# A change to a kernel

A Trainium2 kernel in raw Bass. Each change is traced through the code before it is run; then its result is given, and at the end why.

## The inputs

From the reference program:

~~~python
kernel_name = 'mk_gnn_preln_d1_gnn_r64_7d6331'
~~~

The reference program's inputs, by name, type and shape:

~~~text
x: float32 [100000, 128]
src: int32 [25000]
dst: int32 [25000]
edge_attr_20: float32 [25000, 20]
edge_weight: float32 [25000]
L0_gnn_W_in2f: float32 [128, 128]
L0_gnn_W_f1: float32 [20, 128]
L0_gnn_b_f1: float32 [128]
L0_gnn_W_f2: float32 [128, 128]
L0_gnn_b_f2: float32 [128]
L0_gnn_W_o1: float32 [128, 128]
L0_gnn_b_o1: float32 [128]
L0_gnn_W_o2: float32 [128, 128]
L0_gnn_b_o2: float32 [128]
~~~

## The kernel

This version passes the check below. Lines that stand in the diff are not repeated here, as marked.

~~~python
import math
from contextlib import ExitStack
import concourse.bass as bass
from concourse import mybir
F32 = mybir.dt.float32
BF16 = mybir.dt.bfloat16
I32 = mybir.dt.int32
ALU = mybir.AluOpType
ACT = mybir.ActivationFunctionType
P = 128
NODES = 100000
EDGES = 25000
D = 128
RBF = 20
LN_EPS = 1e-5
LN2 = math.log(2.0)
EXP_CAP = 2.0**60
RSQRT_MAGIC = float(0x5F3759DF)
NEWTON = 3
TPC = 4
CHUNK = TPC * P
CHUNKS = -(-EDGES // CHUNK)
TILES = CHUNKS * TPC
GROUP = 7
GROUPS = CHUNKS // GROUP
GT = GROUP * TPC
TAIL = EDGES - (CHUNKS - 1) * CHUNK
ZROWS = 2048
ZBLOCKS = -(-NODES // ZROWS)
DUMP = ZBLOCKS * ZROWS
CLEAR_GROUPS = 1 + (ZBLOCKS - GROUP) // (2 * GROUP)
assert GROUP + 2 * GROUP * (CLEAR_GROUPS - 1) == ZBLOCKS
ROWS = 1024
RPP = ROWS // P
BLOCK = RPP * D
BLOCKS = -(-NODES // ROWS)
HALVES = 2 * BLOCKS
SLOTS = 7
LAG = 2
BGROUP = SLOTS
BGROUPS = BLOCKS // BGROUP
HGROUP = 2 * BGROUP
assert CHUNKS == GROUP * GROUPS and BLOCKS == BGROUP * BGROUPS and ROWS == 2 * TPC * P
def gnn_layer(nc, x, src, dst, edge_attr, edge_weight, w_in2f, w_f1, b_f1, w_f2, b_f2, w_o1, b_o1, w_o2, b_o2, out):
    agg = nc.dram_tensor("agg", (DUMP + CHUNK, D), F32, kind="Internal").ap()
    src_padded = nc.dram_tensor("src_padded", (CHUNKS, CHUNK), I32, kind="Internal").ap()
    with ExitStack() as ctx:
        def sb(name, shape, dt=F32):
            return ctx.enter_context(nc.sbuf_tensor(name, shape, dt))
        def ps(name):
            return ctx.enter_context(nc.psum_tensor(name, [P, CHUNK], F32))
        def sem(name):
            return ctx.enter_context(nc.semaphore(name))
        rows_io = sb("rows_io", [P, TILES * D])
        agg_in_sb = rows_io[:, 0 : SLOTS * BLOCK].rearrange("p (k f) -> p k f", k=SLOTS)
        x_sb = sb("x_sb", [P, SLOTS, BLOCK])
        feats = sb("feats", [P, CHUNKS, TPC * RBF])
        src_all = sb("src_all", [P, GROUP, CHUNK], I32)
        dst_idx = sb("dst_idx", [P, TILES], I32)
        agg_idx = sb("agg_idx", [P, TILES], I32)
# ... lines 61 to 71 stand in the diff
        ln_b = sb("ln_b", [P, GT])
        rsq = sb("rsq", [P, GT])
        h = sb("h", [P, CHUNK])
        hT = sb("hT", [P, CHUNK])
        g = sb("g", [P, CHUNK])
        feat_in = sb("feat_in", [P, TPC * RBF])
        featT = sb("featT", [TPC * RBF, P])
        soft1 = sb("soft1", [P, CHUNK])
        act1 = sb("act1", [P, CHUNK])
        msg = sb("msg", [P, CHUNK])
        pairs = [sb(f"pairs{j}", [P, CHUNK - j * P]) for j in range(TPC)]
# ... lines 83 to 89 stand in the diff
        w2 = sb("w2", [P, D])
        wo1 = sb("wo1", [P, D])
        wo2 = sb("wo2", [P, D])
        half = sb("half", [P, 1])
        b1 = sb("b1", [P, 1])
# ... lines 95 to 116 stand in the diff
        s_src = sem("s_src")
        s_pad = sem("s_pad")
        s_wts = sem("s_wts")
        s_par = sem("s_par")
        s_bias = sem("s_bias")
        s_feat = sem("s_feat")
        s_zero = sem("s_zero")
        s_ident = sem("s_ident")
        s_iota = sem("s_iota")
        s_prep = sem("s_prep")
# ... lines 127 to 133 stand in the diff
        stored = [sem(f"stored{k}") for k in range(SLOTS)]
        bn_done = sem("bn_done")
        ln_step = sem("ln_step")
        h_done = sem("h_done")
        hT_ps = sem("hT_ps")
        hT_sb = sem("hT_sb")
        g_ps = sem("g_ps")
        g_sb = sem("g_sb")
        feat_sb = sem("feat_sb")
        fT_ps = sem("fT_ps")
        fT_sb = sem("fT_sb")
        a1_ps = sem("a1_ps")
        exp1 = sem("exp1")
        cap1 = sem("cap1")
        log1 = sem("log1")
# ... lines 149 to 155 stand in the diff
        aggT_ps = sem("aggT_ps")
        aggT_sb = sem("aggT_sb")
        z2_ps = sem("z2_ps")
        exp2 = sem("exp2")
        cap2 = sem("cap2")
        log2 = sem("log2")
# ... lines 162 to 167 stand in the diff
        def block_rows(ap, m):
            at = min(m * ROWS, NODES - ROWS) if isinstance(m, int) else m * ROWS
            return ap[bass.ds(at, ROWS), :].rearrange("(p r) d -> p (r d)", p=P)
        full = CHUNKS - 1
        full_edges = full * CHUNK
        @block.sync
        def _(sp):
            def load_rows(tile, v, s):
                sp.dma_start(tile[0:full, :], v[0:full_edges].rearrange("(n i) -> n i", i=CHUNK)).then_inc(s, 16)
                sp.dma_start(tile[full:CHUNKS, 0:TAIL], v[full_edges:EDGES].rearrange("(n i) -> n i", n=1)).then_inc(s, 16)
            sp.wait_ge(s_init, 1)
            load_rows(dst_rows, dst, s_dst)
            sp.wait_ge(s_init, 2)
            load_rows(src_rows, src, s_src)
            sp.wait_ge(s_init, 3)
# ... lines 183 to 189 stand in the diff
            sp.wait_ge(s_init, 5)
            for i in range(TPC):
                sp.dma_start(w1_at[i * RBF : (i + 1) * RBF, i, :], w_f1[:, :]).then_inc(s_par, 16)
# ... lines 193 to 199 stand in the diff
                sp.dma_start(src_all[:, c, :], src_padded[bass.ds(n, 1), :].to_broadcast([P, CHUNK])).then_inc(src_in[c], 16)
            for c in range(GROUP):
                load_src(c, c)
            sp.wait_ge(s_init, 6)
            def clear(zb):
                sp.dma_start(agg[bass.ds(zb * ZROWS, ZROWS), :].rearrange("(p r) d -> p (r d)", p=P), zeros).then_inc(s_zero, 16)
            dump = agg[DUMP : DUMP + CHUNK, :].rearrange("(p r) d -> p (r d)", p=P)
            sp.dma_start(dump, x_sb[:, 0, 0:CHUNK]).then_inc(s_zero, 16)
            for zb in range(GROUP):
                clear(zb)
# ... lines 210 to 216 stand in the diff
            with sp.Fori(1, CLEAR_GROUPS) as group:
                next_src(group, 2)
            with sp.Fori(CLEAR_GROUPS, GROUPS) as group:
                next_src(group, 0)
            def load_x(m, k):
                sp.dma_start(x_sb[:, k, :], block_rows(x, m)).then_inc(x_in[k], 16)
# ... lines 223 to 229 stand in the diff
            for m in range(SLOTS - LAG):
                load_agg(m, m)
            def turn(group, first=False, last=False):
                for k in range(BGROUP):
                    m = group * BGROUP + k
                    sp.wait_ge(added, 2 * m + 2)
                    if last and k == BGROUP - 1:
                        sp.wait_ge(stored[k - 1], 16 * BGROUPS)
                    sp.dma_start(block_rows(out, m), x_sb[:, k, :]).then_inc(stored[k], 16)
                    back = k - LAG
                    if back >= 0:
                        sp.wait_ge(stored[back], group * 16 + 16)
                    elif not first:
                        sp.wait_ge(stored[back % BGROUP], group * 16)
                    if not (last and back >= 0):
                        load_x(m + SLOTS - LAG, back % BGROUP)
                        load_agg(m + SLOTS - LAG, back % BGROUP)
            turn(0, first=True)
            with sp.Fori(1, BGROUPS - 1) as group:
                turn(group)
            turn(BGROUPS - 1, last=True)
            for k in range(BGROUP - LAG, BGROUP):
                sp.wait_ge(stored[k], 16 * BGROUPS)
# ... lines 253 to 262 stand in the diff
            for t in range(TILES):
                chunk = t // TPC
                c = chunk % GROUP
                if t % TPC == 0 and chunk >= GROUP:
                    gp.wait_ge(gathered[c], 16 * TPC * (chunk // GROUP))
                gp.indirect_dma_start(
                    rows_io[:, t * D : (t + 1) * D], None, x[:, :], bass.IndirectOffsetOnAxis(dst_idx[:, t : t + 1], 0)
                ).then_inc(gathered[c], 16)
            gp.wait_ge(s_zero, 16 * (ZBLOCKS + 1))
            for t in range(TILES):
# ... lines 273 to 285 stand in the diff
                act.activation(feat_in[:, :], feats[:, bass.ds(n, 1), :].rearrange("q n k -> q (n k)"), ACT.Copy).then_inc(feat_sb, 1)
            def evac_featT(n):
                act.wait_ge(fT_ps, n + 1)
                act.activation(featT[:, :], ps_fT, ACT.Copy).then_inc(fT_sb, 1)
            def exp_1(n):
                act.wait_ge(a1_ps, n + 1)
                act.activation(soft1[:, :], ps_a1[:, :], ACT.Exp, bias=b1[:, :]).then_inc(exp1, 1)
            def log_1(n):
                act.wait_ge(cap1, n + 1)
                act.activation(soft1[:, :], soft1[:, :], ACT.Ln, bias=half[:, :], scale=0.5).then_inc(log1, 1)
            def evac_hT(n):
                act.wait_ge(hT_ps, n + 1)
                act.activation(hT[:, :], ps_hT[:, :], ACT.Copy).then_inc(hT_sb, 1)
            def evac_g(n, first=False):
                if not first:
# ... lines 301 to 310 stand in the diff
                    copy_feats(n + 2)
                if ahead >= 1:
                    exp_1(n + 1)
            act.preload_act_table_set("natural_log_exp_and_others")
            act.wait_ge(s_feat, 32)
            act.wait_ge(s_init, 7)
            act.wait_ge(s_bias, 64)
            copy_feats(0)
            evac_featT(0)
            copy_feats(1)
            exp_1(0)
            step(0, first=True)
            with act.Fori(1, CHUNKS - 2) as n:
# ... lines 324 to 329 stand in the diff
                    act.activation(soft2[u % 2][:, :], soft2[u % 2][:, :], ACT.Ln, bias=half[:, :], scale=0.5).then_inc(log2, 1)
                if out_of & 1:
                    act.wait_ge(aggT_ps, b + 1)
                    act.activation(aggT[u % 2][:, :], ps_aggT[u % 2][:, :], ACT.Copy).then_inc(aggT_sb, 1)
                if out_of & 2:
                    act.wait_ge(z2_ps, b)
                    k = (u - 1) % 2
                    act.activation(soft2[k][:, :], ps_z2[k][:, :], ACT.Exp, bias=bo1[:, :]).then_inc(exp2, 1)
            for u in range(HGROUP):
                half_block(u, u, (1, 3)[u] if u < 2 else 7)
            with act.Fori(1, BGROUPS) as group:
                for u in range(HGROUP):
                    half_block(group * HGROUP + u, u, 7)
            half_block(HALVES, 0, 6)
            half_block(HALVES + 1, 1, 4)
        @block.tensor
        def _(pe):
            def transpose_feats(n):
                pe.wait_ge(feat_sb, n + 1)
                pe.transpose(ps_fT, feat_in[:, :], ident[:, :]).then_inc(fT_ps, 1)
            def filter_1(n, first=False):
                if not first:
                    pe.wait_ge(act1_sb, n)
                pe.wait_ge(fT_sb, n + 1)
# ... lines 354 to 371 stand in the diff
                    tr = pe.transpose(ps_hT[:, j * P : (j + 1) * P], h[:, j * P : (j + 1) * P], ident[:, :])
                tr.then_inc(hT_ps, 1)
            def in2f(n, first=False):
# ... lines 375 to 391 stand in the diff
                transpose_h(n)
                in2f(n, first)
# ... lines 394 to 402 stand in the diff
                else:
                    pe.wait_ge(s_wts, 32)
                for j in range(TPC):
# ... lines 406 to 412 stand in the diff
            step(0, first=True)
            step(1, second=True)
            with pe.Fori(2, CHUNKS - 1) as n:
                step(n)
            step(CHUNKS - 1, ahead=False)
            sum_pairs(CHUNKS - 1)
            def half_block(b, u, group, parts=7, early=False):
                if parts & 1:
                    k = u // 2
                    if u % 2 == 0:
                        pe.wait_ge(agg_in[k], group * 16 + 16)
                    for j in range(TPC):
                        at = (u % 2 * TPC + j) * D
                        tr = pe.transpose(ps_aggT[u % 2][:, j * P : (j + 1) * P], agg_in_sb[:, k, at : at + D], ident[:, :])
                    tr.then_inc(aggT_ps, 1)
                if parts & 4:
                    k = (u - 3) % 2
# ... lines 430 to 436 stand in the diff
                    pe.matmul(ps_z2[k][:, :], wo1[:, :], aggT[k][:, :], start=True, stop=True).then_inc(z2_ps, 1)
            pe.wait_ge(msgs_ready, CHUNKS)
            for u in range(HGROUP):
                half_block(u, u, 0, 1 if u < 1 else 3 if u < 3 else 7, early=u < 5)
            with pe.Fori(1, BGROUPS) as group:
                for u in range(HGROUP):
                    half_block(group * HGROUP + u, u, group)
            half_block(HALVES, 0, None, 6)
            half_block(HALVES + 1, 1, None, 4)
            half_block(HALVES + 2, 2, None, 4)
        @block.vector
        def _(dve):
            dve.memset(dst_rows, 0).then_inc(s_init, 1)
            dve.memset(src_rows, DUMP + CHUNK - 1).then_inc(s_init, 1)
            dve.memset(weight_rows[:, :], 0.0).then_inc(s_init, 1)
            dve.memset(w1_at[:, :, :], 0.0).then_inc(s_init, 1)
            dve.memset(feats[:, full, :], 0.0).then_inc(s_init, 1)
            dve.memset(zeros, 0.0).then_inc(s_init, 1)
            dve.memset(half[:, :], 0.5).then_inc(s_init, 1)
            mine = 0
            def own(instruction):
                nonlocal mine
                mine += 1
                instruction.then_inc(s_mine, 1)
                dve.wait_ge(s_mine, mine)
            def columns(table, bank):
                return dve.tensor_copy(table.rearrange("p (n j) -> p n j", j=TPC), bank[:, 0:TILES].rearrange("p (j n) -> p n j", j=TPC))
            dve.wait_ge(s_dst, 32)
            dve.tensor_copy(dst_rows_f[0:CHUNKS, :], dst_rows[0:CHUNKS, :]).then_inc(s_prep, 1)
# ... lines 466 to 497 stand in the diff
                for j in range(TPC):
                    bn = dve.bn_stats(stats[:, c * TPC + j, :], rows_io[:, tile_cols(n * TPC + j)])
                bn.then_inc(bn_done, 1)
            LN_STEPS = 12 + 3 * NEWTON
            def finish_stats(group):
                k = 0
                def then(instruction):
                    nonlocal k
                    k += 1
                    instruction.then_inc(ln_step, 1)
                    dve.wait_ge(ln_step, group * LN_STEPS + k)
                mean0, mean1, m20, m21 = (stats[:, :, i] for i in (1, 4, 2, 5))
                dve.wait_ge(bn_done, (group + 1) * GROUP)
                then(dve.tensor_tensor(mean[:, :], mean0, mean1, ALU.add))
                then(dve.tensor_tensor(ln_a[:, :], mean0, mean1, ALU.subtract))
                then(dve.tensor_tensor(var[:, :], m20, m21, ALU.add))
                then(dve.tensor_scalar(mean[:, :], mean[:, :], 0.5, None, ALU.mult))
                then(dve.scalar_tensor_tensor(ln_a[:, :], ln_a[:, :], 0.25, ln_a[:, :], ALU.mult, ALU.mult))
                then(dve.tensor_scalar(var[:, :], var[:, :], 1.0 / D, LN_EPS, ALU.mult, ALU.add))
                then(dve.tensor_tensor(var[:, :], var[:, :], ln_a[:, :], ALU.add))
                then(dve.tensor_single_scalar(ln_b[:, :].bitcast(I32), var[:, :].bitcast(I32), 1, ALU.logical_shift_right))
                then(dve.tensor_scalar(rsq[:, :].bitcast(I32), ln_b[:, :].bitcast(I32), -1.0, RSQRT_MAGIC, ALU.mult, ALU.add))
                for _ in range(NEWTON):
                    then(dve.tensor_tensor(ln_a[:, :], rsq[:, :], rsq[:, :], ALU.mult))
# ... lines 522 to 547 stand in the diff
                for j in range(TPC):
                    k, cols = c * TPC + j, slice(j * D, (j + 1) * D)
                    op = dve.scalar_tensor_tensor(msg[:, cols], ps_w[:, cols], scale[:, k : k + 1], g[:, cols], ALU.mult, ALU.mult)
                op.then_inc(msg_sb, 1)
            def centre(n, c):
                for j in range(TPC):
# ... lines 554 to 581 stand in the diff
            for c in range(GROUP):
                step(c, c, 0, first=c == 0)
            finish_stats(1)
            with dve.Fori(1, GROUPS - 1) as group:
                for c in range(GROUP):
                    step(group * GROUP + c, c, group)
# ... lines 588 to 594 stand in the diff
                        dve.wait_ge(o_ps, b - 3)
                    dve.wait_ge(log2, b - 1)
                    k = u % 2
                    dve.scalar_tensor_tensor(act2[k][:, :], ps_z2[k][:, :], bo1_ln2[:, :], soft2[k][:, :], ALU.add, ALU.max).then_inc(act2_sb, 1)
                if parts & 2:
                    dve.wait_ge(exp2, b)
                    k = (u - 1) % 2
                    dve.tensor_scalar(soft2[k][:, :], soft2[k][:, :], EXP_CAP, None, ALU.min).then_inc(cap2, 1)
# ... lines 603 to 609 stand in the diff
            for u in range(1, HGROUP):
                half_block(u, u, 0, 2 if u < 2 else 3 if u < 3 else 7, early=u < 4)
            with dve.Fori(1, BGROUPS) as group:
                for u in range(HGROUP):
                    half_block(group * HGROUP + u, u, group)
            half_block(HALVES, 0, BGROUPS)
            half_block(HALVES + 1, 1, BGROUPS, 5)
            half_block(HALVES + 2, 2, BGROUPS, 4)
_INS = [
    "x", "src", "dst", "edge_attr_20", "edge_weight", "L0_gnn_W_in2f", "L0_gnn_W_f1", "L0_gnn_b_f1",
    "L0_gnn_W_f2", "L0_gnn_b_f2", "L0_gnn_W_o1", "L0_gnn_b_o1", "L0_gnn_W_o2", "L0_gnn_b_o2",
]
def kernel(**inputs):
    import numpy as _np
    import concourse.bacc as _bacc
    from concourse import mybir as _mybir
    from concourse.bass_utils import run_bass_kernel_spmd as _run
    nc = _bacc.Bacc("TRN2", target_bir_lowering=False, num_devices=1)
    arrays, args = {}, []
    for name in _INS:
        a = _np.ascontiguousarray(inputs[name])
        arrays[f"in_{name}_dram"] = a
        args.append(nc.dram_tensor(f"in_{name}_dram", a.shape, _mybir.dt.from_np(a.dtype), kind="ExternalInput").ap())
    args.append(nc.dram_tensor("out_0_dram", (NODES, D), F32, kind="ExternalOutput").ap())
    gnn_layer(nc, *args)
    r = _run(nc, [arrays], core_ids=[0])
    return r.results[0]["out_0_dram"]
~~~

## The check

Each version is built for the chip and then run in the instruction-level simulator with its race detector on. The run must end, and the outputs must be finite and agree with the reference within bounds. A version can fail by a data race, a semaphore race, a deadlock, NaN or inf, wrong values, a read of memory that it has not written, or a refusal by the build. The simulator fills memory that was never written with NaN and refuses most reads of bytes that still belong to an earlier tile.

## Change 1, to the kernel above

~~~diff
--- before.py
+++ after.py
@@ -61,11 +61,16 @@
         src_cols = sb("src_cols", [P, 2, TILES])
         weight = sb("weight", [P, TILES])
         dump_row = sb("dump_row", [P, TPC])
+        dump_row_1 = sb("dump_row_1", [P, TPC])
         stats = sb("stats", [P, GT, 6])
         mean = sb("mean", [P, GT])
         per_edge = sb("per_edge", [P, 3, TPC + GT])
-        scale, src_now, src_less_dump = (per_edge[:, i, :] for i in range(3))
-        later = sb("later", [P, TPC])
+        src_now, src_less_dump, scale = (per_edge[:, i, :] for i in range(3))
+        count = sb("count", [P, TPC])
+        again = sb("again", [P, TPC])
+        last = sb("last", [P, 2, TPC])
+        last_before = sb("last_before", [P, 2, TPC])
+        last_bf = sb("last_bf", [P, TPC], BF16)
         picked = sb("picked", [P, TPC])
         var = sb("var", [P, GT])
         ln_a = sb("ln_a", [P, GT])
@@ -83,7 +88,9 @@
         aggT = [sb(f"aggT{k}", [P, CHUNK]) for k in range(2)]
         soft2 = [sb(f"soft2{k}", [P, CHUNK]) for k in range(2)]
         act2 = [sb(f"act2{k}", [P, CHUNK]) for k in range(2)]
+        onward = [None, aggT[0][:, 0:P], aggT[0][:, P : 3 * P], aggT[1][:, 0 : 3 * P]]
         ident = sb("ident", [P, P])
+        ident_bf = sb("ident_bf", [P, P], BF16)
         ones_bf = sb("ones_bf", [P, P], BF16)
         w_in = sb("w_in", [P, D])
         w1_at = sb("w1_at", [TPC * RBF, TPC, D])
@@ -95,22 +102,24 @@
         bo1 = sb("bo1", [P, 1])
         b1_ln2 = sb("b1_ln2", [P, 1])
         bo1_ln2 = sb("bo1_ln2", [P, 1])
-        bias_rows = [sb(f"bias_rows{k}", [P, D]) for k in range(2)]
-        bias_bf = [sb(f"bias_bf{i}", [P, D], BF16) for i in range(3)]
-        bias_parts = [sb(f"bias_parts{k}", [P, D], BF16) for k in range(2)]
+        b2_rows = sb("b2_rows", [P, D])
+        bo2_rows = sb("bo2_rows", [P, D])
+        b2_bf = [sb(f"b2_bf{i}", [P, D], BF16) for i in range(3)]
+        b2_parts = sb("b2_parts", [P, TPC, D], BF16)
         dst_rows = hT[:, :].bitcast(I32)
         dst_rows_f = g
         src_rows = act1[:, :].bitcast(I32)
         src_rows_f = soft1
         weight_rows = msg
         zeros = x_sb[:, 0:2, :]
-        later_mask = x_sb[:, 2, 0:CHUNK]
+        pair_mask = x_sb[:, 2, 0:CHUNK]
         dump_i = x_sb[:, 3, 0:TPC].bitcast(I32)
-        bank = [ps(f"bank{k}") for k in range(7)]
+        bank = [ps(f"bank{k}") for k in range(6)]
         ps_mask = ps("ps_mask")
-        ps_hT, ps_g, ps_a1, ps_w, ps_sum = bank[0:5]
+        ps_hT, ps_g, ps_a1, ps_w, ps_sum, ps_last = bank
         ps_fT = ps_hT[0 : TPC * RBF, 0:P]
         ps_aggT, ps_z2, ps_o = bank[0:2], bank[2:4], bank[4:6]
+        seen = sem("seen")
         s_mine = sem("s_mine")
         s_init = sem("s_init")
         s_dst = sem("s_dst")
@@ -127,7 +136,7 @@
         s_pprep = sem("s_pprep")
         agg_done = sem("agg_done")
         gathered = [sem(f"gathered{c}") for c in range(GROUP)]
-        scattered = sem("scattered")
+        scattered = [sem(f"scattered{j}") for j in range(TPC)]
         src_in = [sem(f"src_in{c}") for c in range(GROUP)]
         x_in = [sem(f"x_in{k}") for k in range(SLOTS)]
         agg_in = [sem(f"agg_in{k}") for k in range(SLOTS)]
@@ -149,7 +158,12 @@
         act1_sb = sem("act1_sb")
         w_ps = sem("w_ps")
         pairs_sb = sem("pairs_sb")
+        last_sb = sem("last_sb")
+        last_ps = sem("last_ps")
+        onward_sb = sem("onward_sb")
         picked_sb = sem("picked_sb")
+        chosen = sem("chosen")
+        rows_set = sem("rows_set")
         msg_sb = sem("msg_sb")
         sum_ps = sem("sum_ps")
         msgs_ready = sem("msgs_ready")
@@ -162,6 +176,7 @@
         act2_sb = sem("act2_sb")
         o_ps = sem("o_ps")
         added = sem("added")
+        biased = sem("biased")
         block = ctx.enter_context(nc.Block())
         def tile_cols(t):
             return bass.ds(t * D, D)
@@ -183,7 +198,7 @@
             load_rows(weight_rows, edge_weight, s_wts)
             for tile, v in ((b1, b_f1), (bo1, b_o1)):
                 sp.dma_start(tile[:, :], v.rearrange("(p a) -> p a", a=1)).then_inc(s_bias, 16)
-            for tile, v in zip(bias_rows, (b_f2, b_o2)):
+            for tile, v in ((b2_rows, b_f2), (bo2_rows, b_o2)):
                 sp.dma_start(tile[:, :], v.rearrange("(a d) -> a d", a=1).to_broadcast([P, D])).then_inc(s_bias, 16)
             for tile, v in ((w_in, w_in2f), (w2, w_f2), (wo1, w_o1), (wo2, w_o2)):
                 sp.dma_start(tile[:, :], v[:, :]).then_inc(s_par, 16)
@@ -193,7 +208,7 @@
             by_quad = edge_attr[0:full_edges, :].rearrange("(n q i) k -> q n (i k)", q=P, i=TPC)
             sp.dma_start(feats[:, 0:full, :], by_quad).then_inc(s_feat, 16)
             sp.dma_start(feats[0 : TAIL // TPC, full, :], edge_attr[full_edges:EDGES, :].rearrange("(q i) k -> q (i k)", i=TPC)).then_inc(s_feat, 16)
-            sp.wait_ge(s_src, 32)
+            sp.wait_ge(s_prep, 4)
             sp.dma_start(src_padded[:, :], src_rows[0:CHUNKS, :]).then_inc(s_pad, 16)
             sp.wait_ge(s_pad, 16)
             def load_src(n, c):
@@ -210,7 +225,7 @@
             def next_src(group, clears):
                 for c in range(GROUP):
                     n = group * GROUP + c
-                    sp.wait_ge(pairs_sb, n - GROUP + 1)
+                    sp.wait_ge(onward_sb, n - GROUP)
                     load_src(n, c)
                     for i in range(clears):
                         clear(n * clears - GROUP * (clears - 1) + i)
@@ -223,7 +238,7 @@
             def load_agg(m, k):
                 sp.dma_start(agg_in_sb[:, k, :], block_rows(agg, m)).then_inc(agg_in[k], 16)
             sp.wait_ge(s_zero, 16 * (ZBLOCKS + 1))
-            sp.wait_ge(s_prep, 5)
+            sp.wait_ge(s_prep, 6)
             for m in range(SLOTS - LAG):
                 load_x(m, m)
             sp.wait_ge(agg_done, 1)
@@ -253,10 +268,12 @@
         @block.gpsimd
         def _(gp):
             gp.memset(ident[:, :], 0.0).then_inc(s_ident, 1)
-            gp.memset(later_mask, 0.0).then_inc(s_ident, 1)
-            gp.wait_ge(s_ident, 2)
+            gp.memset(pair_mask, 0.0).then_inc(s_ident, 1)
+            gp.memset(ident_bf[:, :], 0.0).then_inc(s_ident, 1)
+            gp.wait_ge(s_ident, 3)
+            gp.affine_select(out=ident_bf[:, :], in_=ident_bf[:, :], compare_op=ALU.not_equal, fill=1.0, base=0, pattern=[[-1, P]], channel_multiplier=1).then_inc(s_ident, 1)
             gp.affine_select(out=ident[:, :], in_=ident[:, :], compare_op=ALU.not_equal, fill=1.0, base=0, pattern=[[-1, P]], channel_multiplier=1).then_inc(s_ident, 1)
-            gp.affine_select(out=later_mask, in_=later_mask, compare_op=ALU.is_ge, fill=1.0, base=0, pattern=[[-1, CHUNK]], channel_multiplier=1).then_inc(s_ident, 1)
+            gp.affine_select(out=pair_mask, in_=pair_mask, compare_op=ALU.is_ge, fill=1.0, base=-1, pattern=[[-1, CHUNK]], channel_multiplier=1).then_inc(s_ident, 1)
             gp.iota(dump_i, pattern=[[P, TPC]], base=DUMP, channel_multiplier=1).then_inc(s_iota, 1)
             gp.memset(ones_bf[:, :], 1.0).then_inc(s_iota, 1)
             gp.wait_ge(s_prep, 2)
@@ -273,13 +290,20 @@
                 chunk, j = divmod(t, TPC)
                 if j == 0:
                     gp.wait_ge(msgs_ready, chunk + 1)
-                    if chunk:
-                        gp.wait_ge(scattered, 16 * TPC * chunk)
+                    gp.wait_ge(rows_set, chunk + 1)
+                if chunk:
+                    gp.wait_ge(scattered[j], 16 * chunk)
                 gp.indirect_dma_start(
                     agg[:, :], bass.IndirectOffsetOnAxis(agg_idx[:, t : t + 1], 0), rows_io[:, t * D : (t + 1) * D], None, compute_op=ALU.add
-                ).then_inc(scattered, 16)
-            gp.wait_ge(scattered, 16 * TILES)
+                ).then_inc(scattered[j], 16)
+            for j in range(TPC):
+                gp.wait_ge(scattered[j], 16 * CHUNKS)
             gp.sem_inc(agg_done, 1)
+            with gp.Fori(0, BGROUPS) as group:
+                for k in range(BGROUP):
+                    gp.wait_ge(x_in[k], group * 16 + 16)
+                    rows = x_sb[:, k, :].rearrange("p (r d) -> p r d", d=D)
+                    gp.tensor_tensor(rows, rows, bo2_rows[:, :].rearrange("p (a d) -> p a d", a=1).to_broadcast([P, RPP, D]), ALU.add).then_inc(biased, 1)
         @block.scalar
         def _(act):
             def copy_feats(n):
@@ -301,10 +325,16 @@
                     act.wait_ge(msg_sb, n)
                 act.wait_ge(g_ps, n + 1)
                 act.activation(g[:, :], ps_g[:, :], ACT.Copy).then_inc(g_sb, 1)
+            def evac_sum(n):
+                act.wait_ge(sum_ps, n + 1)
+                act.sem_inc(seen, 1)
+                act.activation(rows_io[:, bass.ds(n * CHUNK, CHUNK)], ps_sum[:, :], ACT.Copy).then_inc(msgs_ready, 1)
             def step(n, first=False, ahead=2):
                 evac_hT(n)
                 log_1(n)
                 evac_g(n, first)
+                if not first:
+                    evac_sum(n - 1)
                 if ahead >= 1:
                     evac_featT(n + 1)
                 if ahead >= 2:
@@ -324,6 +354,7 @@
                 step(n)
             step(CHUNKS - 2, ahead=1)
             step(CHUNKS - 1, ahead=0)
+            evac_sum(CHUNKS - 1)
             def half_block(b, u, out_of=3):
                 if out_of & 4:
                     act.wait_ge(cap2, b - 1)
@@ -354,18 +385,18 @@
                 for i in range(TPC):
                     mm = pe.matmul(ps_a1[:, i::TPC], w1_at[:, i, :], featT[:, :], start=True, stop=True)
                 mm.then_inc(a1_ps, 1)
-            def rows_product(bank, lhs, w, parts):
+            def rows_product(bank, lhs, w, parts=None):
+                if parts is not None:
+                    pe.matmul(bank[:, :], ones_bf[:, :], parts, start=True, stop=True)
                 for j in range(TPC):
                     tile = bank[:, j * D : (j + 1) * D]
-                    if parts is not None:
-                        pe.matmul(tile, ones_bf[:, :], parts[:, :], start=True, stop=False)
-                    mm = pe.matmul(tile, lhs[:, j * P : (j + 1) * P], w[:, :], start=parts is None, stop=True)
+                    mm = pe.matmul(tile, lhs[:, j * P : (j + 1) * P], w[:, :], start=parts is None, stop=True, skip_group_check=parts is not None)
                 return mm
             def filter_2(n, first=False):
                 if not first:
                     pe.wait_ge(msg_sb, n)
                 pe.wait_ge(act1_sb, n + 1)
-                rows_product(ps_w, act1, w2, bias_parts[0]).then_inc(w_ps, 1)
+                rows_product(ps_w, act1, w2, b2_parts[:, :, :].rearrange("p j d -> p (j d)")).then_inc(w_ps, 1)
             def transpose_h(n):
                 pe.wait_ge(h_done, n + 1)
                 for j in range(TPC):
@@ -375,17 +406,25 @@
                 if not first:
                     pe.wait_ge(g_sb, n)
                 pe.wait_ge(hT_sb, n + 1)
-                rows_product(ps_g, hT, w_in, None).then_inc(g_ps, 1)
+                rows_product(ps_g, hT, w_in).then_inc(g_ps, 1)
             def sum_pairs(n, first=False):
                 if not first:
                     pe.wait_ge(msgs_ready, n)
+                    pe.wait_ge(onward_sb, n)
                 pe.wait_ge(pairs_sb, n + 1)
                 pe.wait_ge(msg_sb, n + 1)
                 for to in range(TPC):
-                    for j in range(to + 1):
-                        at = (to - j) * P
-                        mm = pe.matmul(ps_sum[:, to * D : (to + 1) * D], pairs[j][:, at : at + P], msg[:, j * D : (j + 1) * D], start=j == 0, stop=j == to)
+                    terms = [(pairs[j][:, (to - j) * P : (to - j + 1) * P], msg[:, j * D : (j + 1) * D]) for j in range(to + 1)]
+                    if not first:
+                        terms += [(onward[i][:, to * P : (to + 1) * P], rows_io[:, bass.ds((n - 1) * CHUNK + i * D, D)]) for i in range(to + 1, TPC)]
+                    for q, (lhs, rhs) in enumerate(terms):
+                        mm = pe.matmul(ps_sum[:, to * D : (to + 1) * D], lhs, rhs, start=q == 0, stop=q == len(terms) - 1)
                 mm.then_inc(sum_ps, 1)
+            def spread_last(n):
+                pe.wait_ge(last_sb, n + 1)
+                for j in range(TPC - 1):
+                    mm = pe.matmul(ps_last[:, j * P : (j + 1) * P], last_bf[:, j : j + 1].to_broadcast([P, P]), ident_bf[:, :], start=True, stop=True)
+                mm.then_inc(last_ps, 1)
             def step(n, first=False, second=False, ahead=True):
                 if not first:
                     sum_pairs(n - 1, first=second)
@@ -394,9 +433,11 @@
                 if ahead:
                     transpose_feats(n + 1)
                 filter_2(n, first)
+                if not first:
+                    spread_last(n)
                 if ahead:
                     filter_1(n + 1)
-            pe.wait_ge(s_ident, 4)
+            pe.wait_ge(s_ident, 6)
             for k, rows in enumerate((dst_rows_f, src_rows_f, weight_rows)):
                 if k < 2:
                     pe.wait_ge(s_prep, (1, 3)[k])
@@ -406,7 +447,7 @@
                     tr = pe.transpose(bank[k][:, j * CHUNKS : (j + 1) * CHUNKS], rows[0:CHUNKS, j * P : (j + 1) * P], ident[0:CHUNKS, 0:CHUNKS])
                 tr.then_inc(s_pprep, 1)
             pe.wait_ge(s_par, 16 * 8)
-            pe.wait_ge(s_prep, 5)
+            pe.wait_ge(s_prep, 6)
             pe.wait_ge(s_iota, 2)
             transpose_feats(0)
             filter_1(0, first=True)
@@ -430,7 +471,7 @@
                     if not early:
                         pe.wait_ge(added, b - 4)
                     pe.wait_ge(act2_sb, b - 2)
-                    rows_product(ps_o[k], act2[k], wo2, bias_parts[1]).then_inc(o_ps, 1)
+                    rows_product(ps_o[k], act2[k], wo2).then_inc(o_ps, 1)
                 if parts & 2:
                     k = (u - 1) % 2
                     pe.wait_ge(aggT_sb, b)
@@ -466,32 +507,36 @@
             dve.wait_ge(s_pprep, 1)
             columns(dst_idx[:, :], bank[0]).then_inc(s_prep, 1)
             dve.wait_ge(s_src, 32)
-            dve.tensor_copy(src_rows_f[0:CHUNKS, :], src_rows[0:CHUNKS, :]).then_inc(s_prep, 1)
-            dve.wait_ge(s_ident, 4)
-            own(dve.tensor_copy(ps_mask[:, :], later_mask))
+            dve.tensor_scalar(src_rows_f[0:CHUNKS, :], src_rows[0:CHUNKS, :], 1.0, None, ALU.add).then_inc(s_prep, 1)
+            dve.wait_ge(s_prep, 3)
+            dve.tensor_copy(src_rows[0:CHUNKS, :], src_rows_f[0:CHUNKS, :]).then_inc(s_prep, 1)
+            dve.wait_ge(s_ident, 6)
+            own(dve.tensor_copy(ps_mask[:, :], pair_mask))
             dve.wait_ge(s_iota, 1)
             own(dve.tensor_copy(dump_row[:, :], dump_i))
+            own(dve.tensor_scalar(dump_row_1[:, :], dump_row[:, :], 1.0, None, ALU.add))
             dve.wait_ge(s_pprep, 3)
             own(columns(src_cols[:, 0, :], bank[1]))
             tiles = "p (n j) -> p n j"
             own(dve.tensor_tensor(
                 src_cols[:, 1, :].rearrange(tiles, j=TPC), src_cols[:, 0, :].rearrange(tiles, j=TPC),
-                dump_row[:, :].rearrange("p (a j) -> p a j", a=1).to_broadcast([P, CHUNKS, TPC]), ALU.subtract,
+                dump_row_1[:, :].rearrange("p (a j) -> p a j", a=1).to_broadcast([P, CHUNKS, TPC]), ALU.subtract,
             ))
             own(dve.memset(per_edge[:, :, :], 0.0))
             columns(weight[:, :], bank[2]).then_inc(s_prep, 1)
             dve.wait_ge(s_bias, 64)
             own(dve.tensor_scalar(b1_ln2[:, :], b1[:, :], -LN2, None, ALU.add))
             own(dve.tensor_scalar(bo1_ln2[:, :], bo1[:, :], -LN2, None, ALU.add))
-            for rows, parts in zip(bias_rows, bias_parts):
-                own(dve.memset(parts[:, :], 0.0))
-                for i in range(3):
-                    own(dve.tensor_copy(bias_bf[i][:, :], rows[:, :]))
-                    if i < 2:
-                        own(dve.tensor_tensor(rows[:, :], rows[:, :], bias_bf[i][:, :], ALU.subtract))
-                    own(dve.tensor_copy(parts[32 * i : 32 * i + 1, :], bias_bf[i][32 * i : 32 * i + 1, :]))
+            own(dve.memset(b2_parts[:, :, :], 0.0))
+            for i in range(3):
+                own(dve.tensor_copy(b2_bf[i][:, :], b2_rows[:, :]))
+                if i < 2:
+                    own(dve.tensor_tensor(b2_rows[:, :], b2_rows[:, :], b2_bf[i][:, :], ALU.subtract))
+                one = slice(32 * i, 32 * i + 1)
+                own(dve.tensor_copy(b2_parts[one, :, :], b2_bf[i][one, :].rearrange("p (a d) -> p a d", a=1).to_broadcast([1, TPC, D])))
+            own(dve.memset(again[:, :], 0.0))
             dve.wait_ge(s_pad, 16)
-            dve.wait_ge(s_prep, 4)
+            dve.wait_ge(s_prep, 5)
             dve.nop().then_inc(s_prep, 1)
             def stats_of(n, c, group):
                 dve.wait_ge(gathered[c], 16 * TPC * (group + 1))
@@ -522,26 +567,41 @@
                     then(dve.scalar_tensor_tensor(ln_a[:, :], ln_a[:, :], -0.5, var[:, :], ALU.mult, ALU.mult))
                     then(dve.scalar_tensor_tensor(rsq[:, :], ln_a[:, :], 1.5, rsq[:, :], ALU.add, ALU.mult))
                 then(dve.tensor_copy(per_edge[:, :, 0:TPC], per_edge[:, :, GT:]))
-                then(dve.tensor_copy(per_edge[:, 1:3, TPC:], src_cols[:, :, bass.ds(group * GT, GT)]))
+                then(dve.tensor_copy(per_edge[:, 0:2, TPC:], src_cols[:, :, bass.ds(group * GT, GT)]))
                 then(dve.tensor_tensor(scale[:, TPC:], rsq[:, :], weight[:, bass.ds(group * GT, GT)], ALU.mult))
                 assert k == LN_STEPS
-            def find_pairs(n, c, group):
-                before = group + 1 if c else group
-                dve.wait_ge(src_in[(c - 1) % GROUP], before * 16)
-                if not (isinstance(n, int) and n == 0):
+            def find_pairs(n, c, group, first=False):
+                dve.wait_ge(src_in[c], group * 16 + 16)
+                if not first:
                     dve.wait_ge(sum_ps, n)
                 for j in range(TPC):
-                    k = c * TPC + j
+                    k = (c + 1) * TPC + j
                     op = dve.scalar_tensor_tensor(
-                        pairs[j][:, :], src_all[:, (c - 1) % GROUP, j * P :], src_now[:, k : k + 1], ps_mask[:, 0 : CHUNK - j * P],
-                        ALU.is_equal, ALU.mult, accum_out=later[:, j : j + 1],
+                        pairs[j][:, :], src_all[:, c, j * P :], src_now[:, k : k + 1], ps_mask[:, 0 : CHUNK - j * P],
+                        ALU.is_equal, ALU.mult, accum_out=count[:, j : j + 1],
                     )
                 op.then_inc(pairs_sb, 1)
+                dve.tensor_copy(last_before[:, :, :], last[:, :, :])
                 dve.wait_ge(pairs_sb, n + 1)
-                dve.scalar_tensor_tensor(picked[:, :], later[:, :], 0.0, src_less_dump[:, c * TPC : (c + 1) * TPC], ALU.is_equal, ALU.mult).then_inc(picked_sb, 1)
-            def set_rows(n):
-                dve.wait_ge(picked_sb, n + 1)
-                dve.tensor_tensor(agg_idx[:, bass.ds(n * TPC, TPC)], picked[:, :], dump_row[:, :], ALU.add)
+                now = slice((c + 1) * TPC, (c + 2) * TPC)
+                twice = count[:, :].rearrange("p (a j) -> p a j", a=1).to_broadcast([P, 2, TPC])
+                dve.tensor_scalar(last_bf[:, :], count[:, :], 1.0, None, ALU.is_equal).then_inc(last_sb, 1)
+                dve.scalar_tensor_tensor(last[:, :, :], twice, 1.0, per_edge[:, 0:2, now], ALU.is_equal, ALU.mult).then_inc(picked_sb, 1)
+            def find_onward(n, c):
+                dve.wait_ge(last_ps, n + 1)
+                dve.wait_ge(picked_sb, n + 2)
+                for i in range(1, TPC):
+                    op = dve.scalar_tensor_tensor(
+                        onward[i], src_all[:, c, 0 : i * P], last_before[:, 0, i : i + 1], ps_last[:, 0 : i * P],
+                        ALU.is_equal, ALU.mult, accum_out=again[:, i : i + 1],
+                    )
+                op.then_inc(onward_sb, 1)
+                dve.wait_ge(onward_sb, n + 1)
+                set_rows(n, last_before[:, 1, :])
+            def set_rows(n, of_last):
+                dve.scalar_tensor_tensor(picked[:, :], again[:, :], 0.0, of_last, ALU.is_equal, ALU.mult).then_inc(chosen, 1)
+                dve.wait_ge(chosen, n + 1)
+                dve.tensor_tensor(agg_idx[:, bass.ds(n * TPC, TPC)], picked[:, :], dump_row[:, :], ALU.add).then_inc(rows_set, 1)
             def messages(n, c):
                 dve.wait_ge(w_ps, n + 1)
                 dve.wait_ge(g_sb, n + 1)
@@ -554,28 +614,20 @@
                     k = c * TPC + j
                     op = dve.tensor_scalar(h[:, j * P : (j + 1) * P], rows_io[:, tile_cols(n * TPC + j)], mean[:, k : k + 1], 0.0, ALU.subtract, ALU.max)
                 op.then_inc(h_done, 1)
-            def add_pairs(n):
-                dve.wait_ge(sum_ps, n + 1)
-                dve.wait_ge(msg_sb, n + 1)
-                dve.tensor_tensor(rows_io[:, bass.ds(n * CHUNK, CHUNK)], ps_sum[:, :], msg[:, :], ALU.add).then_inc(msgs_ready, 1)
-            def step(n, c, group, first=False, now=True, lead=True):
-                if not first:
-                    find_pairs(n - 1, c, group)
+            def step(n, c, group, first=False, lead=True):
+                if not first:
                     messages(n - 1, c)
-                    set_rows(n - 1)
-                if now:
-                    if not first:
-                        dve.wait_ge(hT_ps, n)
-                    centre(n, c)
-                    dve.wait_ge(exp1, n + 1)
-                    dve.tensor_scalar(soft1[:, :], soft1[:, :], EXP_CAP, None, ALU.min).then_inc(cap1, 1)
+                    dve.wait_ge(hT_ps, n)
+                centre(n, c)
+                dve.wait_ge(exp1, n + 1)
+                dve.tensor_scalar(soft1[:, :], soft1[:, :], EXP_CAP, None, ALU.min).then_inc(cap1, 1)
                 if lead:
                     stats_of(n + GROUP, c, group + 1)
-                if now:
-                    dve.wait_ge(log1, n + 1)
-                    dve.scalar_tensor_tensor(act1[:, :], ps_a1[:, :], b1_ln2[:, :], soft1[:, :], ALU.add, ALU.max).then_inc(act1_sb, 1)
-                if not first:
-                    add_pairs(n - 1)
+                dve.wait_ge(log1, n + 1)
+                dve.scalar_tensor_tensor(act1[:, :], ps_a1[:, :], b1_ln2[:, :], soft1[:, :], ALU.add, ALU.max).then_inc(act1_sb, 1)
+                find_pairs(n, c, group, first)
+                if not first:
+                    find_onward(n - 1, c)
             for c in range(GROUP):
                 stats_of(c, c, 0)
             finish_stats(0)
@@ -588,7 +640,11 @@
                 finish_stats(group + 1)
             for c in range(GROUP):
                 step((GROUPS - 1) * GROUP + c, c, GROUPS - 1, lead=False)
-            step(CHUNKS, GROUP, GROUPS - 1, now=False, lead=False)
+            messages(CHUNKS - 1, GROUP)
+            dve.memset(again[:, :], 0.0).then_inc(onward_sb, 1)
+            dve.wait_ge(onward_sb, CHUNKS)
+            dve.wait_ge(picked_sb, CHUNKS)
+            set_rows(CHUNKS - 1, last[:, 1, :])
             def half_block(b, u, group, parts=7, early=False):
                 if parts & 1:
                     if not early:
@@ -603,7 +659,7 @@
                 if parts & 4:
                     v = (u - 3) % HGROUP
                     if v % 2 == 0:
-                        dve.wait_ge(x_in[v // 2], (group + 1 if u >= 3 else group) * 16)
+                        dve.wait_ge(biased, (group if u >= 3 else group - 1) * BGROUP + v // 2 + 1)
                     dve.wait_ge(o_ps, b - 2)
                     rows = x_sb[:, v // 2, (v % 2) * CHUNK : (v % 2 + 1) * CHUNK]
                     dve.tensor_tensor(rows, ps_o[v % 2][:, :], rows, ALU.add).then_inc(added, 1)
~~~

### Trace

1. The hunks in order:
- Tiles: `dump_row_1`, `count`, `again`, `last`, `last_before`, `last_bf` and `ident_bf` are new. `per_edge` rows are reordered. `onward` aliases `aggT`. The bias tiles change, and PSUM goes to six banks plus `ps_mask`.
- Semaphores: `seen`, `scattered[4]`, `last_sb`, `last_ps`, `onward_sb`, `chosen`, `rows_set` and `biased` are new.
- sync: `src_padded` is stored after `s_prep` 4, `next_src` waits on `onward_sb`, and the later wait is `s_prep` 6.
- gpsimd: three memsets and three selects, per-tile scatter waits, and a bias add into `x_sb`.
- scalar: `evac_sum`.
- tensor: whole-bank bias matmul, onward terms in `sum_pairs`, and `spread_last`.
- vector: src+1, new `find_pairs`, `find_onward`, `set_rows`, and a new tail.

2. Setup counts. `s_ident` gets 3 memsets and 3 selects, so the waits for 6 are right. `s_prep` goes: dst copy 1, `dst_idx` 2, src+1 into `src_rows_f` 3, copy back 4, weight 5, nop 6. Before the copy back, the Vector queue waits for 3. The sync queue waits for 4 before reading `src_rows`. The PE's wait for 3 only reads `src_rows_f`, which the copy back also only reads. These are all consistent.

3. Space. The large tiles are `rows_io` 100352, `x_sb` 28672, `feats` 15680, `src_all` 14336, twelve tiles of 2048 making 24576, and `pairs` 5120. With the rest the total is near 203500 bytes, against about 208 KiB usable. PSUM has seven banks. No refusal here.

4. Index arithmetic. The mask has `base=-1`, so it is 1 for column >= partition, self included, and `count == 1` marks the last occurrence. `src_cols` holds src+1, and `dump_row_1` is dump+1, so the difference is src-dump. Zero in `last` cannot match src+1 >= 1. `k = (c + 1) * TPC + j` fits the `TPC` offset of `per_edge`, and `messages(CHUNKS - 1, GROUP)` reads columns 28..31 of 32.

5. Bias product. The bf16 matmul with `start=True` covers all 512 columns of the bank and sets their bits. The four following matmuls with `start=False` accumulate. The Trainium skill's PSUM page says a matmul without `first_mm` adds where the bit is set, so the sum is correct. Rows 0, 32 and 64 of `b2_parts` hold the three bf16 parts.

6. Scatter order. Tile (n, to) waits `scattered[to] >= 16 * n`, so only tiles (n-1, i) with i > to may be in flight. `onward[i]` covers columns `0 : i * P`, exactly those tiles. Dump rows repeat only within the same j, which is waited for.

7. Can the three engines deadlock at trip n? The Vector `find_pairs(n)` waits `sum_ps >= n`, from `sum_pairs(n-1)`. That needs `msgs_ready` n-1, `onward_sb` n-1, `pairs_sb` n and `msg_sb` n. All were issued earlier, in Vector step n-1, the messages of step n, and ACT step n-1. `spread_last(n)` needs `last_sb` n+1, and `find_onward(n-1)` needs `last_ps` n, its n-th increment. The tail memset brings `onward_sb` to 48+1=49. No cycle.

8. Are overwritten operands protected? `last_bf` for n+1 is written after `last_ps >= n`. `ps_last` is rewritten by the PE after `last_sb` n+1, which follows the reads of `find_onward(n-2)`. `ps_sum` is rewritten after `msgs_ready >= n`. `onward` is rewritten after `sum_ps >= n`. Each has its wait.

9. `src_all` slots. The old wait was `sp.wait_ge(pairs_sb, n - GROUP + 1)` and the new one is `sp.wait_ge(onward_sb, n - GROUP)`. For n=14, slot 0 holds chunk 7. Its last reader is `find_onward(6, 0)`, whose increment makes `onward_sb` 7, and the wait is for 7, which is right. For n=48 the wait is 41, and `find_onward(40, 6)` is the 41st increment, also right.

10. For n=7 (group 1, c=0) the wait is `onward_sb >= 0`, which holds from the start. Slot 0 holds chunk 0, and there is no `find_onward(-1)`. But `find_pairs(0, 0, 0, first=True)` still reads `src_all[:, 0, j * P :]`. Does anything else hold the sync queue? Between `load_src(0, 0)` and `load_src(7, 0)` stand the six other source loads, `s_init` 6, the dump store and seven clears. None waits for `src_in[0]` or for the Vector engine. So `load_src(7, 0)` is issued while the first load may still be in flight and long before the gathers, statistics and `find_pairs(0)`.

11. Consequences. Two DMAs write the same [128, 512] slot with nothing between them. The Trainium skill's DMA page says two DMAs on the same queue are not ordered and only the completion semaphore orders them. The Vector wait `src_in[0] >= 16` also does not cover the second load, so its read races with chunk 7's write. Both increment `src_in[0]`, so a wait for 16 can be filled by a mix, which is a semaphore race as a companion. n=8 waits for `onward_sb` 1, which follows `find_pairs(1)`, so only slot 0 is open.

12. First read of `last`. `find_pairs` runs `dve.tensor_copy(last_before[:, :, :], last[:, :, :])` at n=0 too. No setup memset names `last`. Its first writer is the later `scalar_tensor_tensor` in the same call. This copy reads never-written bytes, a second fault. It comes after the `src_all` reads of the same call.

13. Remaining: `bo2_rows` is read by gpsimd after `msgs_ready`, which follows ACT's `s_bias` 64. `biased` at group g counts 7 per group, matching `group * BGROUP + v // 2 + 1`.

14. Ranking. The unordered reload of slot 0 is certain by the wait value 0. It is met at the second load or at the first read in `find_pairs(0)`, ahead of the unwritten `last`. The forecast is a data race on `src_all[:, 0]`, with the semaphore race on `src_in[0]` and the unwritten read as next candidates.

Verdict before the run: it fails with a data race (chance of passing: 4 in 100).

### Result

The version failed with a data race.

~~~text
RaceCondition: Single-core race (core 0)
WRITE(src_all) without proper synchronization with prior op WRITE(src_all) that updates src_in0 to 16, but this WRITE only waited on src_in0 >= 0. Both are SDMA packets (numbered per (queue, engine) ring, over the whole run, in the order their producers registered them): prior is packets on HWDGE queue of SP (qSPDynamicHW) engines 0,1,2,3,4,5,6,7,8,9,10,11,12,13,14,15 (#21 on engine 0); current is packets on HWDGE queue of SP (qSPDynamicHW) engines 0,1,2,3,4,5,6,7,8,9,10,11,12,13,14,15 (#36 on engine 0): same ring (engine 0), but no packet from #21 up to (not including) #36 carries DMB or WB,  [cut]
Prior Instruction I-79 :  SP DMACopy wait:S[s_pad]>=16 out=[dt.int32@src_all_set:[[3584, 128], [1, 512]]] in=[dt.int32@src_padded_set:[[0, 128], [1, 512]]] queue=qSPDynamicHW mode=Copy oob_is_err=True cce_op=AluOpType.bypass single_packet=False ant_dge_precooked=True  update:S[src_in0]+=16
Current Instruction I-109 :  SP DMACopy out=[dt.int32@src_all_set:[[3584, 128], [1, 512]], R64[SP_bcreg0_lo:SP_bcreg0_hi]] in=[dt.int32@src_padded_set:R[SP_tmp_107][[0, 128], [1, 512]], R64[SP_bcreg0_lo:SP_bcreg0_hi]] queue=qSPDynamicHW mode=Copy oob_is_err=True cce_op=AluOpType.bypass single_packet=False ant_dge_precooked=True  update:S[src_in0]+=16
~~~

## Trying a fix

Step 10 found it: I-79 is `load_src(0, 0)` and I-109 is the reload in `next_src` at n=7, whose `n - GROUP` gives the ineffective `src_in0 >= 0`. The wait must follow step 0's readers. Step 12's unwritten `last` needs its memset too.

~~~diff
--- before.py
+++ after.py
@@ -226,5 +226,5 @@
                 for c in range(GROUP):
                     n = group * GROUP + c
-                    sp.wait_ge(onward_sb, n - GROUP)
+                    sp.wait_ge(onward_sb, n - GROUP + 1)
                     load_src(n, c)
                     for i in range(clears):
@@ -536,4 +536,5 @@
                 own(dve.tensor_copy(b2_parts[one, :, :], b2_bf[i][one, :].rearrange("p (a d) -> p a d", a=1).to_broadcast([1, TPC, D])))
             own(dve.memset(again[:, :], 0.0))
+            own(dve.memset(last[:, :, :], 0.0))
             dve.wait_ge(s_pad, 16)
             dve.wait_ge(s_prep, 5)
~~~

At n=7 the reload now waits for `find_onward(0, 1)`, which follows `find_pairs(0)` and its wait for the first load. Later trips wait one step longer, for `find_onward(n - GROUP)`, which needs chunks up to n-6 only, so no cycle forms. The largest count is 42 of 49. The memset gives the first copy of `last` zeros. The overlapping scatters and the tail remain the main hidden risks; a pass is likelier than not. Chance of passing: 76 in 100.

The patched version failed with a data race.

~~~text
RaceCondition: Single-core race (core 0)
WRITE(last) without proper synchronization with prior op READ(last) which is DVE instruction #95, but this WRITE is only synchronized with DVE instructions through #94.
Prior Instruction I-3279 : DVE TensorCopy out=[dt.float32@last_before_set:[[8, 128], [1, 8]]] in=[dt.float32@last_set:[[8, 128], [1, 8]]] 
Current Instruction I-3282 : DVE TensorScalarPtr out=[dt.float32@last_set:[[8, 128], [1, 8]]] in=[dt.float32@count_set:[[4, 128], [0, 2], [1, 4]], 1, dt.float32@per_edge_set+4:[[96, 128], [32, 2], [1, 4]]] op0=AluOpType.is_equal reverse0=False op1=AluOpType.mult reverse1=False apply_transpose=False is_tensor_scalar_addr=False is_scalar_tensor_tensor=True is_tensor_tensor_scan=False negate_second_output=False  update:S[picked_sb]++1
~~~

### A second try, on top of the first

The `src_all` message is gone, so the first fault no longer shows; one that it hid does. I-3279, Vector instruction #95, is the copy of `last` into `last_before`; I-3282 is the `scalar_tensor_tensor` that rewrites `last`. The increment of `pairs_sb` sits on the last pair operation, issued just before the copy. So `dve.wait_ge(pairs_sb, n + 1)` covers Vector instructions through #94 and leaves #95 open. The change put the copy on the wrong side of that increment; steps 8 and 12 passed over this overwrite. A repair must complete the copy before `last` is written. Issued ahead of the pair loop, it is covered by the same wait. A new semaphore would also do but is not needed. Elsewhere `chosen`, `onward_sb` and `picked_sb` are waited for before reuse.

~~~diff
--- before.py
+++ after.py
@@ -576,4 +576,5 @@
                 if not first:
                     dve.wait_ge(sum_ps, n)
+                dve.tensor_copy(last_before[:, :, :], last[:, :, :])
                 for j in range(TPC):
                     k = (c + 1) * TPC + j
@@ -583,5 +584,4 @@
                     )
                 op.then_inc(pairs_sb, 1)
-                dve.tensor_copy(last_before[:, :, :], last[:, :, :])
                 dve.wait_ge(pairs_sb, n + 1)
                 now = slice((c + 1) * TPC, (c + 2) * TPC)
~~~

The copy now precedes the pair operations, so the wait on `pairs_sb` covers its read before `last` is rewritten. It still follows the `sum_ps` wait, which from n=1 implies that the previous write of `last` ended, and the old readers of `last_before` are behind `onward_sb` and `chosen`. No count or space changes. What remains is a hidden fault in the scatters or the output phase, which have not been reached; a pass is likelier than not. Chance of passing: 76 in 100.

The patched version passed the check.

The pass confirms that the three patched places together suffice for the check; no run tested the memset alone, and the patched version was not run on a chip. The patch cures both reported races. The `+ 1` also makes each reload from n=8 on wait one step longer than the readers of its slot need. The first try's "`n - GROUP` gives the ineffective `src_in0 >= 0`" is false: it gives `onward_sb >= 0`, and the message's count is on another semaphore.

## Why change 1 failed

The deciding rule for the slot is the Trainium skill's DMA page: the same queue does not order a later DMA's write after an earlier DMA's write; a wait for the earlier one's completion semaphore does. Before the change, the wait for `pairs_sb` 1 at this trip followed a `find_pairs` that had itself waited for `src_in[0]` 16.

The second race follows the check's rule: program order on the Vector queue does not by itself order a write after an earlier read. A wait or an explicit drain must cover the reader. The copy of `last` was new, so nothing had protected it.

A chip can be harmed by the first fault: nothing keeps chunk 7's sources out of slot 0 before `find_pairs(0)` compares them. The damage itself was not run. For the second race, neither the code nor the message shows whether the later write could overtake the copy's read on a chip.

The trace in hindsight. Steps 10 and 11 decided the first fault. The trace missed the second: step 8 asks whether overwritten operands are protected but leaves out `last`, and step 12 looks only at its first read.

Step 10 is false in "None waits for `src_in[0]` or for the Vector engine": `s_init` 6 is a Vector memset increment, though made in setup and no protection for the slot. Its "long before the gathers" is also false: the last wait before the first gathers is for `s_prep` 2, while the source loads wait for `s_pad`, whose store waits for `s_prep` 4, so these gathers may be issued first.

Step 6 is false in "only tiles (n-1, i) with i > to may be in flight": tiles (n, i) with i < to may be too. The `count == 1` selection keeps their real rows distinct.

Step 12's unwritten read is present in the failing code, where `last` has no writer before the copy at n=0. The patched version's memset supplies one. No run reported that read, the read race on slot 0 or the mixed `src_in[0]` counts.

To carry over. When a buffer-reuse wait moves to a semaphore of a later pipeline stage, compute its value at the first reuse. If it is 0, check what else orders the first load and its reader before the reload. For a tile copied and then rewritten, check that a wait or an explicit drain between the two covers the copy, on the same engine too.
